# A change to a kernel

A Trainium2 kernel in Tile for eight cores. Each change is traced through the code before it is run; then its result is given, and at the end why.

## The inputs

From the reference program:

~~~python
kernel_name = 'mk_flamingo_gated_d1_seqx_r8_c4bdaf'
~~~

The reference program's inputs, by name, type and shape, before any split over the cores:

~~~text
x: bfloat16 [64, 64, 128]
ctx_1024: bfloat16 [64, 64, 128]
g_xattn: bfloat16 [1]
g_ffn: bfloat16 [1]
L0_ffn_shared_w1: bfloat16 [512, 128]
L0_ffn_shared_w2: bfloat16 [128, 512]
L0_ffn_experts_w1: bfloat16 [8, 512, 128]
L0_ffn_experts_w2: bfloat16 [8, 128, 512]
L0_ffn_gate_w: bfloat16 [8, 128]
~~~

## The kernel

This version passes the check below.

~~~python
import concourse.bass as bass
import concourse.tile as tile
from concourse import mybir
from concourse.replica_groups import get_dma_mask_from_physical, logical_to_physical_core_id
from concourse.libnrt import PhysicalAddress
F32 = mybir.dt.float32
BF16 = mybir.dt.bfloat16
ALU = mybir.AluOpType
ACT = mybir.ActivationFunctionType
ENG = mybir.EngineType
P = 128
TOK = 512
GROUPS = ((0, 1), (P, 2), (3 * P, 1))
NG = len(GROUPS)
NE = 8
NX = NE + 1
OWN = NE // 2
HID = 512
NJ = HID // P
LAG = 3
EPS = 1e-5
BATCH = 64
def input_shard_spec():
    return {
        "x": (("core_a", "core_b", "hbm"), None, None),
        "ctx_1024": (("core_a", "core_b", "hbm"), None, None),
        "L0_ffn_experts_w1": ("hbm", None, None),
        "L0_ffn_experts_w2": ("hbm", None, None),
    }
MINE = (1, 3, 5, 6)
MATE = (2, 4, 7, 8)
COLUMN = {e: c for c, e in enumerate(MINE + MATE)}
def kernel(tc, ins, outs):
    nc = tc.nc
    with (
        tc.sbuf_pool(name="const", bufs=1) as const,
        tc.sbuf_pool(name="work", bufs=1) as work,
        tc.sbuf_pool(name="hp", bufs=4) as hp,
        tc.psum_pool(name="pup", bufs=4) as pup,
        tc.psum_pool(name="pdn", bufs=3) as pdn,
        tc.psum_pool(name="ptr", bufs=1) as ptr,
    ):
        wT = [const.tile([P, 2, NJ, P], BF16, name=f"wT{e}") for e in range(NX)]
        recv = [work.tile([P, 8, nb, P], BF16, name=f"recv{g}") for g, (_, nb) in enumerate(GROUPS)]
        res = [work.tile([P, nb, P], BF16, name=f"res{g}") for g, (_, nb) in enumerate(GROUPS)]
        with tc.collective(replica_groups=[list(range(8))],
                           shared_outs=[r[:] for r in recv] + [wT[e][:] for e in MATE],
                           sems=2 * NG + OWN) as cc:
            with tc.manual_schedule(engines={ENG.PE, ENG.Activation, ENG.DVE, ENG.Pool, ENG.SP}):
                body(tc, nc, cc, ins, outs[0], const, work, hp, pup, pdn, ptr, wT, recv, res)
def body(tc, nc, cc, ins, out, const, work, hp, pup, pdn, ptr, wT, recv, res):
    def tokens(name, g):
        lo, nb = GROUPS[g]
        return ins[name].rearrange("b s d -> (b s) d")[lo:lo + nb * P].rearrange("(p b) d -> p b d", b=nb)
    xt = [work.tile([P, nb, P], BF16, name=f"xt{g}") for g, (_, nb) in enumerate(GROUPS)]
    kt = [work.tile([P, nb, P], BF16, name=f"kt{g}") for g, (_, nb) in enumerate(GROUPS)]
    gx = const.tile([P, 1], BF16, name="gx")
    gf = const.tile([P, 1], BF16, name="gf")
    gwt = const.tile([NE, P], BF16, name="gwt")
    nc.sync.dma_start(out=xt[0][:], in_=tokens("x", 0))
    nc.scalar.dma_start(out=kt[0][:], in_=tokens("ctx_1024", 0))
    nc.scalar.dma_start(out=kt[1][:], in_=tokens("ctx_1024", 1))
    nc.scalar.dma_start(out=xt[1][:], in_=tokens("x", 1))
    w1, w2 = {}, {}
    def load(which, first, n):
        dst, shape, name = ((w1, [P, n, NJ, P], "w1"), (w2, [P, n, HID], "w2"))[which]
        t = const.tile(shape, BF16, name=f"{name}_{first}")
        if first is None:
            src = (ins["L0_ffn_shared_w1"].rearrange("(p j) d -> p j d", j=NJ), ins["L0_ffn_shared_w2"][:, :])[which]
            nc.sync.dma_start(out=t[:, 0], in_=src)
            dst[0] = t[:, 0]
        else:
            nc.sync.dma_start(out=t[:], in_=(ew1[:, first:first + n], ew2[:, first:first + n])[which])
            for i in range(n):
                dst[MINE[first + i]] = t[:, i]
    ew1 = ins["L0_ffn_experts_w1"].rearrange("e (p j) d -> p e j d", j=NJ)
    ew2 = ins["L0_ffn_experts_w2"].rearrange("e d h -> d e h")
    load(0, 0, 1)
    load(0, None, 1)
    load(1, 0, 1)
    load(1, None, 1)
    nc.sync.dma_start(out=gwt[:], in_=ins["L0_ffn_gate_w"][:, :])
    load(0, 1, 1)
    load(1, 1, 1)
    load(0, 2, 2)
    nc.sync.dma_start(out=gf[:], in_=ins["g_ffn"][:].partition_broadcast(P))
    load(1, 2, 2)
    nc.sync.dma_start(out=xt[2][:], in_=tokens("x", 2))
    nc.sync.dma_start(out=kt[2][:], in_=tokens("ctx_1024", 2))
    ident = const.tile([P, P], BF16, name="ident")
    perm = const.tile([NE, NE], BF16, name="perm")
    perms = const.tile([NE, 2 * NE], BF16, name="perms")
    mhalf = const.tile([P, 2], F32, name="mhalf")
    tg = const.tile([P, 4], F32, name="tg")
    masks = {nb: const.tile([P, nb, nb, P], F32, name=f"mask{nb}") for nb in (1, 2)}
    zero = const.tile([P, P], BF16, name="zero")
    nc.vector.memset(ident[:], 0.0)
    nc.vector.memset(zero[:], 0.0)
    nc.gpsimd.affine_select(out=ident[:], in_=ident[:], compare_op=ALU.not_equal, fill=1.0,
                            base=0, pattern=[[-1, P]], channel_multiplier=1)
    nc.vector.memset(mhalf[:], -0.5)
    for nb in (1, 2):
        m, n = masks[nb], BATCH // nb
        nc.vector.memset(m[:], 0.0)
        for k in range(P // n):
            nc.vector.memset(m[k * n:k * n + n, :, :, k * n:k * n + n], 1.0)
    def triangle(nb):
        m = masks[nb]
        for b, c in ((0, slice(0, nb)), (1, slice(1, 2)), (1, slice(0, 1))):
            n = c.stop - c.start
            if b < nb:
                nc.gpsimd.affine_select(out=m[:, b, c], in_=m[:, b, c],
                                        compare_op=ALU.is_gt if (b, c.start) == (1, 0) else ALU.is_ge, fill=0.0,
                                        base=0, pattern=([[0, n]] if n > 1 else []) + [[1, P]],
                                        channel_multiplier=-1)
    triangle(1)
    nc.gpsimd.dma_start(out=gx[:], in_=ins["g_xattn"][:].partition_broadcast(P))
    nc.scalar.preload_act_table(ACT.Silu)
    st = {}
    both = lambda f: [f(g, nb) for g, (_, nb) in enumerate(GROUPS)]
    kT = both(lambda g, nb: work.tile([P, nb, P], BF16, name=f"kT{g}"))
    q = both(lambda g, nb: work.tile([P, nb, P], BF16, name=f"q{g}"))
    pT = both(lambda g, nb: work.tile([P, nb, nb, P], BF16, name=f"pT{g}"))
    x1 = both(lambda g, nb: work.tile([P, nb, P], F32, name=f"x1_{g}"))
    xn = both(lambda g, nb: work.tile([P, nb, P], BF16, name=f"xn{g}"))
    xT = both(lambda g, nb: work.tile([P, nb, P], BF16, name=f"xT{g}"))
    acc = both(lambda g, nb: work.tile([P, nb, P], F32, name=f"acc{g}"))
    gates = both(lambda g, nb: work.tile([P, nb, NE], F32, name=f"gates{g}"))
    tiles = lambda g: range(GROUPS[g][1])
    sps, aps, gtmp = {}, {}, {}
    def copy(eng, dst, src):
        (eng.copy if eng is nc.scalar else eng.tensor_copy)(dst, src)
    def stats(src, g, tag):
        nb = GROUPS[g][1]
        s6 = work.tile([P, nb, 6], F32, name=f"s6{tag}{g}")
        mv = work.tile([P, nb, 2], F32, name=f"mv{tag}{g}")
        rs = work.tile([P, nb], F32, name=f"rs{tag}{g}")
        for b in tiles(g):
            nc.vector.bn_stats(s6[:, b], src[:, b])
        for b in tiles(g):
            nc.vector.bn_aggr(mv[:, b], s6[:, b])
        nc.vector.tensor_scalar(rs[:], mv[:, :, 1], EPS, None, ALU.add)
        nc.gpsimd.tensor_tensor(rs[:], rs[:], mhalf[:, 0:nb], ALU.pow)
        st[tag, g] = mv, rs
    def norm(dst, src, g, tag, eng):
        mv, rs = st[tag, g]
        for b in tiles(g):
            eng.tensor_scalar(dst[:, b], src[:, b], mv[:, b, 0:1], rs[:, b:b + 1], ALU.subtract, ALU.mult)
    def warm(n):
        wps = pdn.tile([P, P], F32, name="dps")
        for _ in range(n):
            nc.tensor.matmul(wps[:], lhsT=zero[:], rhs=zero[:], start=True, stop=True)
    def prep(e, which, eng):
        tps = pup.tile([P, NJ, P], BF16, name="ups")
        src = w1[e] if which == 0 else w2[e].rearrange("d (p j) -> d j p", j=NJ)
        for j in range(NJ):
            nc.tensor.transpose(tps[:, j], src[:, j], ident[:])
        copy(eng, wT[e][:, which], tps[:])
    def keys(g, eng):
        kps = ptr.tile([P, GROUPS[g][1], P], BF16, name="tps")
        for b in tiles(g):
            nc.tensor.transpose(kps[:, b], kt[g][:, b], ident[:])
        copy(eng, kT[g][:], kps[:])
    def scores(g):
        nb = GROUPS[g][1]
        sps[g] = pup.tile([P, nb, nb, P], F32, name="ups")
        for b in tiles(g):
            nc.tensor.matmul(sps[g][:, b], lhsT=kT[g][:, b], rhs=kT[g][:], start=True, stop=True)
    def masked(g):
        nc.vector.tensor_tensor(pT[g][:], sps[g][:], masks[GROUPS[g][1]][:], ALU.mult)
    def attend(g):
        aps[g] = pdn.tile([P, GROUPS[g][1], P], F32, name="dps")
        for c in tiles(g):
            nc.tensor.matmul(aps[g][:, c], lhsT=ident[:], rhs=q[g][:, c], start=True, stop=False)
            for b in tiles(g):
                nc.tensor.matmul(aps[g][:, c], lhsT=pT[g][:, b, c], rhs=q[g][:, b],
                                 start=False, stop=(b == GROUPS[g][1] - 1))
    def residual(g):
        nc.vector.scalar_tensor_tensor(x1[g][:], aps[g][:], tg[:, 0:1], xt[g][:], ALU.mult, ALU.add)
    def transposed(g, eng):
        xps = ptr.tile([P, GROUPS[g][1], P], BF16, name="tps")
        for b in tiles(g):
            nc.tensor.transpose(xps[:, b], xn[g][:, b], ident[:])
        copy(eng, xT[g][:], xps[:])
    def gate_rows():
        gps = ptr.tile([P, NE], F32, name="tps")
        nc.tensor.matmul(gps[:], lhsT=gwt[:], rhs=perm[:], start=True, stop=True)
        gwT = const.tile([P, NE], BF16, name="gwT")
        nc.scalar.copy(gwT[:], gps[:])
        return gwT
    def top2(g):
        nb = GROUPS[g][1]
        lps = ptr.tile([P, nb, NE], F32, name="tps")
        for b in tiles(g):
            nc.tensor.matmul(lps[:, b], lhsT=xT[g][:, b], rhs=rows[0][:], start=True, stop=True)
        lg = work.tile([P, nb, NE], F32, name=f"lg{g}")
        m8 = work.tile([P, nb, 8], F32, name=f"m8{g}")
        df = work.tile([P, nb, 1], F32, name=f"df{g}")
        th = work.tile([P, nb, 1], F32, name=f"th{g}")
        nc.vector.tensor_copy(lg[:], lps[:])
        for b in tiles(g):
            nc.vector.max(m8[:, b], lg[:, b])
        nc.vector.tensor_tensor(df[:], m8[:, :, 0:1], m8[:, :, 1:2], ALU.subtract)
        nc.scalar.activation(th[:], df[:], ACT.Tanh, scale=0.5)
        gtmp[g] = lg, m8, th
    def softmax2(g):
        lg, m8, th = gtmp[g]
        nb = GROUPS[g][1]
        ga = work.tile([P, nb, 1], F32, name=f"ga{g}")
        gb = work.tile([P, nb, 1], F32, name=f"gb{g}")
        t1 = work.tile([P, nb, NE], F32, name=f"t1{g}")
        t2 = work.tile([P, nb, NE], F32, name=f"t2{g}")
        v = nc.vector
        v.tensor_scalar(ga[:], th[:], tg[:, 1:2], None, ALU.mult)
        v.tensor_scalar(gb[:], th[:], tg[:, 3:4], tg[:, 2:3], ALU.mult, ALU.add)
        for b in tiles(g):
            v.tensor_scalar(t1[:, b], lg[:, b], m8[:, b, 0:1], ga[:, b], ALU.is_ge, ALU.mult)
            v.tensor_scalar(t2[:, b], lg[:, b], m8[:, b, 1:2], gb[:, b], ALU.is_ge, ALU.mult)
        v.tensor_tensor(gates[g][:], t1[:], t2[:], ALU.add)
    def share(i):
        for arm in tc.SwitchCoreId([ENG.Pool], n=128):
            rank = arm.logical % 8
            half = rank % 2
            here, there = (logical_to_physical_core_id(arm.logical - rank + r) for r in (rank, rank ^ 1))
            if i == 0:
                nc.gpsimd.tensor_copy(perm[:], perms[:, OWN * half:OWN * half + NE])
            to = PhysicalAddress.from_phys(there, node_id=arm.node_id_4)
            cc.remote_dma(wT[MATE[i]][:], wT[MINE[i]][:], remote_sem=cc.sems[i], pid=to.pnc, routing_id=to.rid,
                          dma_engine_mask=get_dma_mask_from_physical(here, there))
            count = bin(get_dma_mask_from_physical(there, here)).count("1")
            cc.wait_inc(cc.sems[i], count, acquire=[wT[MATE[i]][:]])
    warm(20)
    stats(xt[0], 0, "a")
    triangle(2)
    for k in range(2):
        nc.gpsimd.tensor_copy(perms[:, k * NE:(k + 1) * NE], ident[0:NE, 0:NE])
    keys(0, nc.vector)
    warm(4)
    nc.scalar.activation(tg[:, 0:1], gx[:], ACT.Tanh)
    scores(0)
    norm(q[0], xt[0], 0, "a", nc.vector)
    prep(1, 0, nc.scalar)
    masked(0)
    attend(0)
    residual(0)
    prep(0, 0, nc.scalar)
    prep(1, 1, nc.scalar)
    stats(x1[0], 0, "b")
    keys(1, nc.vector)
    prep(0, 1, nc.vector)
    scores(1)
    prep(3, 0, nc.scalar)
    stats(xt[1], 1, "a")
    share(0)
    norm(xn[0], x1[0], 0, "b", nc.vector)
    prep(3, 1, nc.scalar)
    transposed(0, nc.vector)
    share(1)
    nc.scalar.activation(tg[:, 1:2], gf[:], ACT.Tanh)
    nc.vector.tensor_scalar(tg[:, 2:3], tg[:, 1:2], 0.5, None, ALU.mult)
    nc.vector.tensor_scalar(tg[:, 3:4], tg[:, 1:2], -0.5, None, ALU.mult)
    steps = []
    for g, (_, nb) in enumerate(GROUPS):
        steps += [(g, e, s) for e in range(NX) for s in range(nb)]
    first = [steps.index((g, 0, 0)) for g in range(NG)]
    hid, dps, rows = {}, {}, []
    def up(k):
        g, e, s = steps[k]
        nb = GROUPS[g][1]
        js = NJ // nb
        ups = pup.tile([P, js, nb * P], F32, name="ups")
        for j in range(js):
            nc.tensor.matmul(ups[:, j], lhsT=wT[e][:, 0, s * js + j], rhs=xT[g][:], start=True, stop=True)
        hid[k] = hp.tile([P, js, nb, P], BF16, name="hid")
        nc.scalar.activation(hid[k][:], ups[:], ACT.Silu)
    def down(k):
        g, e, s = steps[k]
        nb = GROUPS[g][1]
        js = NJ // nb
        if s == 0:
            dps[g, e] = [pdn.tile([P, nb, P], F32, name="dps")]
        d = dps[g, e][0]
        for b in tiles(g):
            for j in range(js):
                nc.tensor.matmul(d[:, b], lhsT=hid[k][:, j, b], rhs=wT[e][:, 1, s * js + j],
                                 start=(s == 0 and j == 0 and b == 0), stop=(s == nb - 1 and j == js - 1),
                                 skip_group_check=True)
        if s == nb - 1:
            for b in tiles(g):
                gate = tg[:, 1:2] if e == 0 else gates[g][:, b, COLUMN[e]:COLUMN[e] + 1]
                nc.vector.scalar_tensor_tensor(
                    (res if e == NX - 1 else acc)[g][:, b], d[:, b], gate,
                    (x1 if e == 0 else acc)[g][:, b], ALU.mult, ALU.add)
    def gated(g):
        top2(g)
        softmax2(g)
    hooks = {
        1: [lambda: rows.append(gate_rows()), lambda: norm(q[1], xt[1], 1, "a", nc.vector), lambda: masked(1)],
        2: [lambda: prep(MINE[2], 0, nc.scalar), lambda: top2(0)],
        3: [lambda: attend(1), lambda: residual(1), lambda: prep(MINE[3], 0, nc.scalar)],
        4: [lambda: stats(x1[1], 1, "b"), lambda: softmax2(0)],
        5: [lambda: prep(MINE[2], 1, nc.vector), lambda: share(2)],
        6: [lambda: prep(MINE[3], 1, nc.vector), lambda: share(3)],
        8: [lambda: norm(xn[1], x1[1], 1, "b", nc.vector)],
        9: [lambda: transposed(1, nc.scalar)],
        10: [lambda: top2(1)],
        11: [lambda: softmax2(1), lambda: keys(2, nc.scalar)],
        12: [lambda: stats(xt[2], 2, "a"), lambda: scores(2)],
        14: [lambda: norm(q[2], xt[2], 2, "a", nc.vector), lambda: masked(2)],
        15: [lambda: attend(2)],
        16: [lambda: residual(2)],
        17: [lambda: stats(x1[2], 2, "b")],
        20: [lambda: norm(xn[2], x1[2], 2, "b", nc.vector)],
        22: [lambda: transposed(2, nc.scalar)],
        24: [lambda: top2(2)],
        26: [lambda: softmax2(2)],
    }
    for k in range(len(steps) + LAG):
        for f in hooks.get(k, ()):
            f()
        if k < len(steps):
            up(k)
        if k >= LAG:
            down(k - LAG)
            for g in range(NG):
                if k - LAG + 1 == (first[g + 1] if g + 1 < NG else len(steps)):
                    gather(tc, nc, cc, out, recv, res, g)
def gather(tc, nc, cc, out, recv, res, g):
    near, far = cc.sems[OWN + 2 * g:OWN + 2 * g + 2]
    lo, nb = GROUPS[g]
    ov = out.rearrange("b s d -> (b s) d").rearrange("(r t) d -> r t d", t=TOK)[:, lo:lo + nb * P]
    ov = ov.rearrange("r (p b) d -> p r b d", b=nb)
    for arm in tc.SwitchCoreId([ENG.Pool, ENG.SP], n=128):
        rank = arm.logical % 8
        phys = [logical_to_physical_core_id(arm.logical - rank + r) for r in range(8)]
        engines = [0] + [get_dma_mask_from_physical(phys[r], phys[0]) for r in range(1, 8)]
        count = [bin(m).count("1") for m in engines]
        if rank == 0:
            cc.wait_entry_barrier(synchronizes=[recv[g][:]])
            nc.sync.dma_start(out=ov[:, 0], in_=res[g][:])
            cc.wait_inc(near, sum(count[1:4]), acquire=[recv[g][:, 1:4]])
            cc.wait_inc(far, sum(count[4:8]), acquire=[recv[g][:, 4:8]])
            nc.sync.dma_start(out=ov[:, 1:4], in_=recv[g][:, 1:4])
            nc.sync.dma_start(out=ov[:, 4:8], in_=recv[g][:, 4:8])
        else:
            root = PhysicalAddress.from_phys(phys[0], node_id=arm.node_id_4)
            cc.remote_dma(recv[g][:, rank], res[g][:], remote_sem=near if rank < 4 else far, pid=root.pnc,
                          routing_id=root.rid, dma_engine_mask=engines[rank])
~~~

## The check

Each version is built for the chip and then run in the instruction-level simulator with its race detector on. The run must end, and the outputs must be finite and agree with the reference within bounds. A version can fail by a data race, a semaphore race, a deadlock, NaN or inf, wrong values, a read of memory that it has not written, or a refusal by the build. The simulator fills memory that was never written with NaN and refuses most reads of bytes that still belong to an earlier tile. Tile gives a tile its slot at its first write; tiles of one tag take their slots in the order in which the code first writes them, while other ready work may be reordered; a deadlock over slots is found when the kernel is built.

## Change 1, to the kernel above

~~~diff
--- before.py
+++ after.py
@@ -9,17 +9,18 @@
 ACT = mybir.ActivationFunctionType
 ENG = mybir.EngineType
 P = 128
-TOK = 512
-GROUPS = ((0, 1), (P, 2), (3 * P, 1))
-NG = len(GROUPS)
+NT = 4
+BATCH = 64
 NE = 8
 NX = NE + 1
 OWN = NE // 2
+MINE = (1, 3, 5, 6)
+MATE = (2, 4, 7, 8)
+COLUMN = {e: c for c, e in enumerate(MINE + MATE)}
 HID = 512
 NJ = HID // P
 LAG = 3
 EPS = 1e-5
-BATCH = 64
 def input_shard_spec():
     return {
         "x": (("core_a", "core_b", "hbm"), None, None),
@@ -27,9 +28,6 @@
         "L0_ffn_experts_w1": ("hbm", None, None),
         "L0_ffn_experts_w2": ("hbm", None, None),
     }
-MINE = (1, 3, 5, 6)
-MATE = (2, 4, 7, 8)
-COLUMN = {e: c for c, e in enumerate(MINE + MATE)}
 def kernel(tc, ins, outs):
     nc = tc.nc
     with (
@@ -41,26 +39,24 @@
         tc.psum_pool(name="ptr", bufs=1) as ptr,
     ):
         wT = [const.tile([P, 2, NJ, P], BF16, name=f"wT{e}") for e in range(NX)]
-        recv = [work.tile([P, 8, nb, P], BF16, name=f"recv{g}") for g, (_, nb) in enumerate(GROUPS)]
-        res = [work.tile([P, nb, P], BF16, name=f"res{g}") for g, (_, nb) in enumerate(GROUPS)]
+        recv = [work.tile([P, 8, P], BF16, name=f"recv{t}") for t in range(NT)]
+        res = [work.tile([P, P], BF16, name=f"res{t}") for t in range(NT)]
         with tc.collective(replica_groups=[list(range(8))],
                            shared_outs=[r[:] for r in recv] + [wT[e][:] for e in MATE],
-                           sems=2 * NG + OWN) as cc:
+                           sems=2 * NT + OWN) as cc:
             with tc.manual_schedule(engines={ENG.PE, ENG.Activation, ENG.DVE, ENG.Pool, ENG.SP}):
                 body(tc, nc, cc, ins, outs[0], const, work, hp, pup, pdn, ptr, wT, recv, res)
 def body(tc, nc, cc, ins, out, const, work, hp, pup, pdn, ptr, wT, recv, res):
-    def tokens(name, g):
-        lo, nb = GROUPS[g]
-        return ins[name].rearrange("b s d -> (b s) d")[lo:lo + nb * P].rearrange("(p b) d -> p b d", b=nb)
-    xt = [work.tile([P, nb, P], BF16, name=f"xt{g}") for g, (_, nb) in enumerate(GROUPS)]
-    kt = [work.tile([P, nb, P], BF16, name=f"kt{g}") for g, (_, nb) in enumerate(GROUPS)]
+    xa = work.tile([P, NT, P], BF16, name="xa")
+    ka = work.tile([P, NT, P], BF16, name="ka")
+    xt = [xa[:, t] for t in range(NT)]
+    kt = [ka[:, t] for t in range(NT)]
     gx = const.tile([P, 1], BF16, name="gx")
     gf = const.tile([P, 1], BF16, name="gf")
     gwt = const.tile([NE, P], BF16, name="gwt")
-    nc.sync.dma_start(out=xt[0][:], in_=tokens("x", 0))
-    nc.scalar.dma_start(out=kt[0][:], in_=tokens("ctx_1024", 0))
-    nc.scalar.dma_start(out=kt[1][:], in_=tokens("ctx_1024", 1))
-    nc.scalar.dma_start(out=xt[1][:], in_=tokens("x", 1))
+    rows = {n: ins[n].rearrange("b s d -> (b s) d").rearrange("(t p) d -> p t d", p=P) for n in ("x", "ctx_1024")}
+    ew1 = ins["L0_ffn_experts_w1"].rearrange("e (p j) d -> p e j d", j=NJ)
+    ew2 = ins["L0_ffn_experts_w2"].rearrange("e d h -> d e h")
     w1, w2 = {}, {}
     def load(which, first, n):
         dst, shape, name = ((w1, [P, n, NJ, P], "w1"), (w2, [P, n, HID], "w2"))[which]
@@ -73,79 +69,63 @@
             nc.sync.dma_start(out=t[:], in_=(ew1[:, first:first + n], ew2[:, first:first + n])[which])
             for i in range(n):
                 dst[MINE[first + i]] = t[:, i]
-    ew1 = ins["L0_ffn_experts_w1"].rearrange("e (p j) d -> p e j d", j=NJ)
-    ew2 = ins["L0_ffn_experts_w2"].rearrange("e d h -> d e h")
+    nc.sync.dma_start(out=xa[:, 0:1], in_=rows["x"][:, 0:1])
+    nc.scalar.dma_start(out=ka[:, 0:1], in_=rows["ctx_1024"][:, 0:1])
+    nc.scalar.dma_start(out=ka[:, 1:], in_=rows["ctx_1024"][:, 1:])
     load(0, 0, 1)
     load(0, None, 1)
     load(1, 0, 1)
+    nc.sync.dma_start(out=xa[:, 1:], in_=rows["x"][:, 1:])
     load(1, None, 1)
-    nc.sync.dma_start(out=gwt[:], in_=ins["L0_ffn_gate_w"][:, :])
     load(0, 1, 1)
     load(1, 1, 1)
+    nc.sync.dma_start(out=gwt[:], in_=ins["L0_ffn_gate_w"][:, :])
     load(0, 2, 2)
-    nc.sync.dma_start(out=gf[:], in_=ins["g_ffn"][:].partition_broadcast(P))
     load(1, 2, 2)
-    nc.sync.dma_start(out=xt[2][:], in_=tokens("x", 2))
-    nc.sync.dma_start(out=kt[2][:], in_=tokens("ctx_1024", 2))
+    nc.scalar.dma_start(out=gf[:], in_=ins["g_ffn"][:].partition_broadcast(P))
+    nc.scalar.preload_act_table(ACT.Silu)
     ident = const.tile([P, P], BF16, name="ident")
+    zero = const.tile([P, P], BF16, name="zero")
+    mask = const.tile([P, P], F32, name="mask")
     perm = const.tile([NE, NE], BF16, name="perm")
     perms = const.tile([NE, 2 * NE], BF16, name="perms")
-    mhalf = const.tile([P, 2], F32, name="mhalf")
-    tg = const.tile([P, 4], F32, name="tg")
-    masks = {nb: const.tile([P, nb, nb, P], F32, name=f"mask{nb}") for nb in (1, 2)}
-    zero = const.tile([P, P], BF16, name="zero")
+    mhalf = const.tile([P, 1], F32, name="mhalf")
+    tg = const.tile([P, 3], F32, name="tg")
     nc.vector.memset(ident[:], 0.0)
     nc.vector.memset(zero[:], 0.0)
     nc.gpsimd.affine_select(out=ident[:], in_=ident[:], compare_op=ALU.not_equal, fill=1.0,
                             base=0, pattern=[[-1, P]], channel_multiplier=1)
     nc.vector.memset(mhalf[:], -0.5)
-    for nb in (1, 2):
-        m, n = masks[nb], BATCH // nb
-        nc.vector.memset(m[:], 0.0)
-        for k in range(P // n):
-            nc.vector.memset(m[k * n:k * n + n, :, :, k * n:k * n + n], 1.0)
-    def triangle(nb):
-        m = masks[nb]
-        for b, c in ((0, slice(0, nb)), (1, slice(1, 2)), (1, slice(0, 1))):
-            n = c.stop - c.start
-            if b < nb:
-                nc.gpsimd.affine_select(out=m[:, b, c], in_=m[:, b, c],
-                                        compare_op=ALU.is_gt if (b, c.start) == (1, 0) else ALU.is_ge, fill=0.0,
-                                        base=0, pattern=([[0, n]] if n > 1 else []) + [[1, P]],
-                                        channel_multiplier=-1)
-    triangle(1)
+    nc.vector.memset(mask[:], 0.0)
+    for k in range(0, P, BATCH):
+        nc.vector.memset(mask[k:k + BATCH, k:k + BATCH], 1.0)
+    nc.gpsimd.affine_select(out=mask[:], in_=mask[:], compare_op=ALU.is_ge, fill=0.0,
+                            base=0, pattern=[[1, P]], channel_multiplier=-1)
     nc.gpsimd.dma_start(out=gx[:], in_=ins["g_xattn"][:].partition_broadcast(P))
-    nc.scalar.preload_act_table(ACT.Silu)
-    st = {}
-    both = lambda f: [f(g, nb) for g, (_, nb) in enumerate(GROUPS)]
-    kT = both(lambda g, nb: work.tile([P, nb, P], BF16, name=f"kT{g}"))
-    q = both(lambda g, nb: work.tile([P, nb, P], BF16, name=f"q{g}"))
-    pT = both(lambda g, nb: work.tile([P, nb, nb, P], BF16, name=f"pT{g}"))
-    x1 = both(lambda g, nb: work.tile([P, nb, P], F32, name=f"x1_{g}"))
-    xn = both(lambda g, nb: work.tile([P, nb, P], BF16, name=f"xn{g}"))
-    xT = both(lambda g, nb: work.tile([P, nb, P], BF16, name=f"xT{g}"))
-    acc = both(lambda g, nb: work.tile([P, nb, P], F32, name=f"acc{g}"))
-    gates = both(lambda g, nb: work.tile([P, nb, NE], F32, name=f"gates{g}"))
-    tiles = lambda g: range(GROUPS[g][1])
-    sps, aps, gtmp = {}, {}, {}
+    st, sps, aps, gtmp = {}, {}, {}, {}
+    per_tile = lambda name, shape, dt: [work.tile(shape, dt, name=f"{name}{t}") for t in range(NT)]
+    kT = per_tile("kT", [P, P], BF16)
+    q = per_tile("q", [P, P], BF16)
+    pT = per_tile("pT", [P, P], BF16)
+    x1 = per_tile("x1_", [P, P], F32)
+    xn = per_tile("xn", [P, P], BF16)
+    xT = per_tile("xT", [P, P], BF16)
+    acc = per_tile("acc", [P, P], F32)
+    gates = per_tile("gates", [P, NE], F32)
     def copy(eng, dst, src):
         (eng.copy if eng is nc.scalar else eng.tensor_copy)(dst, src)
-    def stats(src, g, tag):
-        nb = GROUPS[g][1]
-        s6 = work.tile([P, nb, 6], F32, name=f"s6{tag}{g}")
-        mv = work.tile([P, nb, 2], F32, name=f"mv{tag}{g}")
-        rs = work.tile([P, nb], F32, name=f"rs{tag}{g}")
-        for b in tiles(g):
-            nc.vector.bn_stats(s6[:, b], src[:, b])
-        for b in tiles(g):
-            nc.vector.bn_aggr(mv[:, b], s6[:, b])
-        nc.vector.tensor_scalar(rs[:], mv[:, :, 1], EPS, None, ALU.add)
-        nc.gpsimd.tensor_tensor(rs[:], rs[:], mhalf[:, 0:nb], ALU.pow)
-        st[tag, g] = mv, rs
-    def norm(dst, src, g, tag, eng):
-        mv, rs = st[tag, g]
-        for b in tiles(g):
-            eng.tensor_scalar(dst[:, b], src[:, b], mv[:, b, 0:1], rs[:, b:b + 1], ALU.subtract, ALU.mult)
+    def stats(src, t, tag):
+        s6 = work.tile([P, 6], F32, name=f"s6{tag}{t}")
+        mv = work.tile([P, 2], F32, name=f"mv{tag}{t}")
+        rs = work.tile([P, 1], F32, name=f"rs{tag}{t}")
+        nc.vector.bn_stats(s6[:], src)
+        nc.vector.bn_aggr(mv[:], s6[:])
+        nc.vector.tensor_scalar(rs[:], mv[:, 1:2], EPS, None, ALU.add)
+        nc.gpsimd.tensor_tensor(rs[:], rs[:], mhalf[:], ALU.pow)
+        st[tag, t] = mv, rs
+    def norm(dst, src, t, tag):
+        mv, rs = st[tag, t]
+        nc.vector.tensor_scalar(dst, src, mv[:, 0:1], rs[:], ALU.subtract, ALU.mult)
     def warm(n):
         wps = pdn.tile([P, P], F32, name="dps")
         for _ in range(n):
@@ -156,67 +136,58 @@
         for j in range(NJ):
             nc.tensor.transpose(tps[:, j], src[:, j], ident[:])
         copy(eng, wT[e][:, which], tps[:])
-    def keys(g, eng):
-        kps = ptr.tile([P, GROUPS[g][1], P], BF16, name="tps")
-        for b in tiles(g):
-            nc.tensor.transpose(kps[:, b], kt[g][:, b], ident[:])
-        copy(eng, kT[g][:], kps[:])
-    def scores(g):
-        nb = GROUPS[g][1]
-        sps[g] = pup.tile([P, nb, nb, P], F32, name="ups")
-        for b in tiles(g):
-            nc.tensor.matmul(sps[g][:, b], lhsT=kT[g][:, b], rhs=kT[g][:], start=True, stop=True)
-    def masked(g):
-        nc.vector.tensor_tensor(pT[g][:], sps[g][:], masks[GROUPS[g][1]][:], ALU.mult)
-    def attend(g):
-        aps[g] = pdn.tile([P, GROUPS[g][1], P], F32, name="dps")
-        for c in tiles(g):
-            nc.tensor.matmul(aps[g][:, c], lhsT=ident[:], rhs=q[g][:, c], start=True, stop=False)
-            for b in tiles(g):
-                nc.tensor.matmul(aps[g][:, c], lhsT=pT[g][:, b, c], rhs=q[g][:, b],
-                                 start=False, stop=(b == GROUPS[g][1] - 1))
-    def residual(g):
-        nc.vector.scalar_tensor_tensor(x1[g][:], aps[g][:], tg[:, 0:1], xt[g][:], ALU.mult, ALU.add)
-    def transposed(g, eng):
-        xps = ptr.tile([P, GROUPS[g][1], P], BF16, name="tps")
-        for b in tiles(g):
-            nc.tensor.transpose(xps[:, b], xn[g][:, b], ident[:])
-        copy(eng, xT[g][:], xps[:])
+    def keys(t, eng):
+        kps = ptr.tile([P, P], BF16, name="tps")
+        nc.tensor.transpose(kps[:], kt[t], ident[:])
+        copy(eng, kT[t][:], kps[:])
+    def scores(t):
+        sps[t] = pdn.tile([P, P], F32, name="dps")
+        nc.tensor.matmul(sps[t][:], lhsT=kT[t][:], rhs=kT[t][:], start=True, stop=True)
+    def masked(t):
+        nc.vector.tensor_tensor(pT[t][:], sps[t][:], mask[:], ALU.mult)
+    def attend(t):
+        aps[t] = pdn.tile([P, P], F32, name="dps")
+        nc.tensor.matmul(aps[t][:], lhsT=ident[:], rhs=q[t][:], start=True, stop=False)
+        nc.tensor.matmul(aps[t][:], lhsT=pT[t][:], rhs=q[t][:], start=False, stop=True)
+    def residual(t):
+        nc.vector.scalar_tensor_tensor(x1[t][:], aps[t][:], tg[:, 0:1], xt[t], ALU.mult, ALU.add)
+    def transposed(t, eng):
+        xps = ptr.tile([P, P], BF16, name="tps")
+        nc.tensor.transpose(xps[:], xn[t][:], ident[:])
+        copy(eng, xT[t][:], xps[:])
     def gate_rows():
         gps = ptr.tile([P, NE], F32, name="tps")
         nc.tensor.matmul(gps[:], lhsT=gwt[:], rhs=perm[:], start=True, stop=True)
         gwT = const.tile([P, NE], BF16, name="gwT")
         nc.scalar.copy(gwT[:], gps[:])
-        return gwT
-    def top2(g):
-        nb = GROUPS[g][1]
-        lps = ptr.tile([P, nb, NE], F32, name="tps")
-        for b in tiles(g):
-            nc.tensor.matmul(lps[:, b], lhsT=xT[g][:, b], rhs=rows[0][:], start=True, stop=True)
-        lg = work.tile([P, nb, NE], F32, name=f"lg{g}")
-        m8 = work.tile([P, nb, 8], F32, name=f"m8{g}")
-        df = work.tile([P, nb, 1], F32, name=f"df{g}")
-        th = work.tile([P, nb, 1], F32, name=f"th{g}")
+        gtmp["w"] = gwT
+    def top2(t):
+        lps = ptr.tile([P, NE], F32, name="tps")
+        nc.tensor.matmul(lps[:], lhsT=xT[t][:], rhs=gtmp["w"][:], start=True, stop=True)
+        lg = work.tile([P, NE], F32, name=f"lg{t}")
+        m8 = work.tile([P, 8], F32, name=f"m8{t}")
+        df = work.tile([P, 1], F32, name=f"df{t}")
+        th = work.tile([P, 1], F32, name=f"th{t}")
         nc.vector.tensor_copy(lg[:], lps[:])
-        for b in tiles(g):
-            nc.vector.max(m8[:, b], lg[:, b])
-        nc.vector.tensor_tensor(df[:], m8[:, :, 0:1], m8[:, :, 1:2], ALU.subtract)
+        nc.vector.max(m8[:], lg[:])
+        nc.vector.tensor_tensor(df[:], m8[:, 0:1], m8[:, 1:2], ALU.subtract)
         nc.scalar.activation(th[:], df[:], ACT.Tanh, scale=0.5)
-        gtmp[g] = lg, m8, th
-    def softmax2(g):
-        lg, m8, th = gtmp[g]
-        nb = GROUPS[g][1]
-        ga = work.tile([P, nb, 1], F32, name=f"ga{g}")
-        gb = work.tile([P, nb, 1], F32, name=f"gb{g}")
-        t1 = work.tile([P, nb, NE], F32, name=f"t1{g}")
-        t2 = work.tile([P, nb, NE], F32, name=f"t2{g}")
+        gtmp[t] = lg, m8, th
+    def softmax2(t):
+        lg, m8, th = gtmp[t]
+        ga = work.tile([P, 1], F32, name=f"ga{t}")
+        gb = work.tile([P, 1], F32, name=f"gb{t}")
+        t1 = work.tile([P, NE], F32, name=f"t1{t}")
+        t2 = work.tile([P, NE], F32, name=f"t2{t}")
+        wide = lambda a: a.broadcast_to([P, NE])
         v = nc.vector
-        v.tensor_scalar(ga[:], th[:], tg[:, 1:2], None, ALU.mult)
-        v.tensor_scalar(gb[:], th[:], tg[:, 3:4], tg[:, 2:3], ALU.mult, ALU.add)
-        for b in tiles(g):
-            v.tensor_scalar(t1[:, b], lg[:, b], m8[:, b, 0:1], ga[:, b], ALU.is_ge, ALU.mult)
-            v.tensor_scalar(t2[:, b], lg[:, b], m8[:, b, 1:2], gb[:, b], ALU.is_ge, ALU.mult)
-        v.tensor_tensor(gates[g][:], t1[:], t2[:], ALU.add)
+        v.tensor_tensor(t1[:], lg[:], wide(m8[:, 0:1]), ALU.is_ge)
+        v.tensor_tensor(ga[:], th[:], tg[:, 1:2], ALU.mult)
+        v.tensor_tensor(t2[:], lg[:], wide(m8[:, 1:2]), ALU.is_ge)
+        v.scalar_tensor_tensor(gb[:], ga[:], -0.5, tg[:, 2:3], ALU.mult, ALU.add)
+        v.tensor_tensor(t1[:], t1[:], wide(ga[:]), ALU.mult)
+        v.tensor_tensor(t2[:], t2[:], wide(gb[:]), ALU.mult)
+        v.tensor_tensor(gates[t][:], t1[:], t2[:], ALU.add)
     def share(i):
         for arm in tc.SwitchCoreId([ENG.Pool], n=128):
             rank = arm.logical % 8
@@ -229,120 +200,96 @@
                           dma_engine_mask=get_dma_mask_from_physical(here, there))
             count = bin(get_dma_mask_from_physical(there, here)).count("1")
             cc.wait_inc(cc.sems[i], count, acquire=[wT[MATE[i]][:]])
+    V, A = nc.vector, nc.scalar
     warm(20)
     stats(xt[0], 0, "a")
-    triangle(2)
     for k in range(2):
         nc.gpsimd.tensor_copy(perms[:, k * NE:(k + 1) * NE], ident[0:NE, 0:NE])
-    keys(0, nc.vector)
+    keys(0, V)
     warm(4)
     nc.scalar.activation(tg[:, 0:1], gx[:], ACT.Tanh)
     scores(0)
-    norm(q[0], xt[0], 0, "a", nc.vector)
-    prep(1, 0, nc.scalar)
+    norm(q[0][:], xt[0], 0, "a")
+    prep(1, 0, A)
     masked(0)
     attend(0)
     residual(0)
-    prep(0, 0, nc.scalar)
-    prep(1, 1, nc.scalar)
-    stats(x1[0], 0, "b")
-    keys(1, nc.vector)
-    prep(0, 1, nc.vector)
+    prep(0, 0, A)
+    prep(1, 1, A)
+    stats(x1[0][:], 0, "b")
+    keys(1, V)
+    prep(0, 1, A)
     scores(1)
-    prep(3, 0, nc.scalar)
+    prep(3, 0, A)
+    share(0)
+    norm(xn[0][:], x1[0][:], 0, "b")
+    transposed(0, V)
     stats(xt[1], 1, "a")
-    share(0)
-    norm(xn[0], x1[0], 0, "b", nc.vector)
-    prep(3, 1, nc.scalar)
-    transposed(0, nc.vector)
-    share(1)
     nc.scalar.activation(tg[:, 1:2], gf[:], ACT.Tanh)
     nc.vector.tensor_scalar(tg[:, 2:3], tg[:, 1:2], 0.5, None, ALU.mult)
-    nc.vector.tensor_scalar(tg[:, 3:4], tg[:, 1:2], -0.5, None, ALU.mult)
-    steps = []
-    for g, (_, nb) in enumerate(GROUPS):
-        steps += [(g, e, s) for e in range(NX) for s in range(nb)]
-    first = [steps.index((g, 0, 0)) for g in range(NG)]
-    hid, dps, rows = {}, {}, []
+    steps = [(t, e) for t in range(NT) for e in range(NX)]
+    hid, dps = {}, {}
     def up(k):
-        g, e, s = steps[k]
-        nb = GROUPS[g][1]
-        js = NJ // nb
-        ups = pup.tile([P, js, nb * P], F32, name="ups")
-        for j in range(js):
-            nc.tensor.matmul(ups[:, j], lhsT=wT[e][:, 0, s * js + j], rhs=xT[g][:], start=True, stop=True)
-        hid[k] = hp.tile([P, js, nb, P], BF16, name="hid")
+        t, e = steps[k]
+        ups = pup.tile([P, NJ, P], F32, name="ups")
+        for j in range(NJ):
+            nc.tensor.matmul(ups[:, j], lhsT=wT[e][:, 0, j], rhs=xT[t][:], start=True, stop=True)
+        hid[k] = hp.tile([P, NJ, P], BF16, name="hid")
         nc.scalar.activation(hid[k][:], ups[:], ACT.Silu)
     def down(k):
-        g, e, s = steps[k]
-        nb = GROUPS[g][1]
-        js = NJ // nb
-        if s == 0:
-            dps[g, e] = [pdn.tile([P, nb, P], F32, name="dps")]
-        d = dps[g, e][0]
-        for b in tiles(g):
-            for j in range(js):
-                nc.tensor.matmul(d[:, b], lhsT=hid[k][:, j, b], rhs=wT[e][:, 1, s * js + j],
-                                 start=(s == 0 and j == 0 and b == 0), stop=(s == nb - 1 and j == js - 1),
-                                 skip_group_check=True)
-        if s == nb - 1:
-            for b in tiles(g):
-                gate = tg[:, 1:2] if e == 0 else gates[g][:, b, COLUMN[e]:COLUMN[e] + 1]
-                nc.vector.scalar_tensor_tensor(
-                    (res if e == NX - 1 else acc)[g][:, b], d[:, b], gate,
-                    (x1 if e == 0 else acc)[g][:, b], ALU.mult, ALU.add)
-    def gated(g):
-        top2(g)
-        softmax2(g)
-    hooks = {
-        1: [lambda: rows.append(gate_rows()), lambda: norm(q[1], xt[1], 1, "a", nc.vector), lambda: masked(1)],
-        2: [lambda: prep(MINE[2], 0, nc.scalar), lambda: top2(0)],
-        3: [lambda: attend(1), lambda: residual(1), lambda: prep(MINE[3], 0, nc.scalar)],
-        4: [lambda: stats(x1[1], 1, "b"), lambda: softmax2(0)],
-        5: [lambda: prep(MINE[2], 1, nc.vector), lambda: share(2)],
-        6: [lambda: prep(MINE[3], 1, nc.vector), lambda: share(3)],
-        8: [lambda: norm(xn[1], x1[1], 1, "b", nc.vector)],
-        9: [lambda: transposed(1, nc.scalar)],
-        10: [lambda: top2(1)],
-        11: [lambda: softmax2(1), lambda: keys(2, nc.scalar)],
-        12: [lambda: stats(xt[2], 2, "a"), lambda: scores(2)],
-        14: [lambda: norm(q[2], xt[2], 2, "a", nc.vector), lambda: masked(2)],
-        15: [lambda: attend(2)],
-        16: [lambda: residual(2)],
-        17: [lambda: stats(x1[2], 2, "b")],
-        20: [lambda: norm(xn[2], x1[2], 2, "b", nc.vector)],
-        22: [lambda: transposed(2, nc.scalar)],
-        24: [lambda: top2(2)],
-        26: [lambda: softmax2(2)],
-    }
+        t, e = steps[k]
+        d = pdn.tile([P, P], F32, name="dps")
+        for j in range(NJ):
+            nc.tensor.matmul(d[:], lhsT=hid[k][:, j], rhs=wT[e][:, 1, j], start=(j == 0), stop=(j == NJ - 1))
+        gate = tg[:, 1:2] if e == 0 else gates[t][:, COLUMN[e]:COLUMN[e] + 1]
+        nc.vector.scalar_tensor_tensor((res if e == NX - 1 else acc)[t][:], d[:], gate,
+                                       (x1 if e == 0 else acc)[t][:], ALU.mult, ALU.add)
+    hooks = {k: [] for k in range(len(steps) + LAG)}
+    for t in range(1, NT):
+        z = NX * (t - 1)
+        if t > 1:
+            hooks[z] += [lambda t=t: keys(t, A), lambda t=t: stats(xt[t], t, "a")]
+            hooks[z + 1] += [lambda t=t: scores(t)]
+        hooks[z + 2] += [lambda t=t: norm(q[t][:], xt[t], t, "a"), lambda t=t: masked(t)]
+        hooks[z + 3] += [lambda t=t: attend(t)]
+        hooks[z + 4] += [lambda t=t: residual(t)]
+        hooks[z + 5] += [lambda t=t: stats(x1[t][:], t, "b")]
+        hooks[z + 7] += [lambda t=t: norm(xn[t][:], x1[t][:], t, "b")]
+        hooks[z + 8] += [lambda t=t: transposed(t, A)]
+    for t in range(NT):
+        z = NX * t
+        hooks[z + 1] += [lambda t=t: top2(t)]
+        hooks[z + 3] += [lambda t=t: softmax2(t)]
+    hooks[0] += [lambda: prep(3, 1, A), lambda: share(1)]
+    hooks[1] = [gate_rows] + hooks[1] + [lambda: prep(MINE[2], 0, A)]
+    hooks[2] += [lambda: prep(MINE[3], 0, A)]
+    hooks[3] += [lambda: prep(MINE[2], 1, V), lambda: share(2)]
+    hooks[4] += [lambda: prep(MINE[3], 1, A), lambda: share(3)]
     for k in range(len(steps) + LAG):
-        for f in hooks.get(k, ()):
+        for f in hooks[k]:
             f()
         if k < len(steps):
             up(k)
         if k >= LAG:
             down(k - LAG)
-            for g in range(NG):
-                if k - LAG + 1 == (first[g + 1] if g + 1 < NG else len(steps)):
-                    gather(tc, nc, cc, out, recv, res, g)
-def gather(tc, nc, cc, out, recv, res, g):
-    near, far = cc.sems[OWN + 2 * g:OWN + 2 * g + 2]
-    lo, nb = GROUPS[g]
-    ov = out.rearrange("b s d -> (b s) d").rearrange("(r t) d -> r t d", t=TOK)[:, lo:lo + nb * P]
-    ov = ov.rearrange("r (p b) d -> p r b d", b=nb)
+            if (k - LAG + 1) % NX == 0:
+                gather(tc, nc, cc, out, recv, res, (k - LAG) // NX)
+def gather(tc, nc, cc, out, recv, res, t):
+    near, far = cc.sems[OWN + 2 * t:OWN + 2 * t + 2]
+    ov = out.rearrange("b s d -> (b s) d").rearrange("(r t p) d -> t p r d", t=NT, p=P)[t]
     for arm in tc.SwitchCoreId([ENG.Pool, ENG.SP], n=128):
         rank = arm.logical % 8
         phys = [logical_to_physical_core_id(arm.logical - rank + r) for r in range(8)]
         engines = [0] + [get_dma_mask_from_physical(phys[r], phys[0]) for r in range(1, 8)]
         count = [bin(m).count("1") for m in engines]
         if rank == 0:
-            cc.wait_entry_barrier(synchronizes=[recv[g][:]])
-            nc.sync.dma_start(out=ov[:, 0], in_=res[g][:])
-            cc.wait_inc(near, sum(count[1:4]), acquire=[recv[g][:, 1:4]])
-            cc.wait_inc(far, sum(count[4:8]), acquire=[recv[g][:, 4:8]])
-            nc.sync.dma_start(out=ov[:, 1:4], in_=recv[g][:, 1:4])
-            nc.sync.dma_start(out=ov[:, 4:8], in_=recv[g][:, 4:8])
+            cc.wait_entry_barrier(synchronizes=[recv[t][:]])
+            nc.sync.dma_start(out=ov[:, 0], in_=res[t][:])
+            cc.wait_inc(near, sum(count[1:4]), acquire=[recv[t][:, 1:4]])
+            cc.wait_inc(far, sum(count[4:8]), acquire=[recv[t][:, 4:8]])
+            nc.sync.dma_start(out=ov[:, 1:4], in_=recv[t][:, 1:4])
+            nc.sync.dma_start(out=ov[:, 4:8], in_=recv[t][:, 4:8])
         else:
             root = PhysicalAddress.from_phys(phys[0], node_id=arm.node_id_4)
-            cc.remote_dma(recv[g][:, rank], res[g][:], remote_sem=near if rank < 4 else far, pid=root.pnc,
+            cc.remote_dma(recv[t][:, rank], res[t][:], remote_sem=near if rank < 4 else far, pid=root.pnc,
                           routing_id=root.rid, dma_engine_mask=engines[rank])
~~~

### Trace

1. Hunks, in order.
 - Constants: `GROUPS`, `NG` and `TOK` go; `NT = 4` arrives, `MINE/MATE/COLUMN` move up.
 - `recv`/`res` become four tiles each; `sems=2 * NT + OWN`.
 - Inputs: `xa`, `ka` are [128,4,128] tiles, with `xt[t]`, `kt[t]` as slices; the DMA order changes, and `gf` moves to the scalar queue.
 - Constants: one `mask`, `mhalf` [P,1], `tg` [P,3]; `triangle` goes.
 - Per-tile buffers, `stats`, `norm`: lose the `b` dimension.
 - `keys/scores/attend/transposed/top2`: single tile; `scores` moves from tag `ups` (pup) to `dps` (pdn).
 - `softmax2`: broadcast `tensor_tensor` operations replace `tensor_scalar`.
 - Prologue: `prep(0, 1, A)`, `share(1)` and `prep(3, 1)` move, `stats(xt[1])` follows `share(0)`.
 - `steps`, `up`, `down`, `hooks`: 36 steps of one tile.
 - `gather`: four calls, new output view.

2. Token order. Does the new view match on both ends? Input `"(t p) d -> p t d"` gives token t·128+p. Output `"(r t p) d -> t p r d"` with `[t]` gives r·512+t·128+p at [p, r]. These agree. `ov[:, 0]` is [128,128] against `res[t]`; `ov[:, 1:4]` is [128,3,128] against `recv[t][:, 1:4]`.

3. Mask. Sequences are 64 tokens and tokens are now consecutive in every tile, so each tile holds two sequences. The memsets put 1.0 at [0:64,0:64] and [64:128,64:128]; `affine_select` keeps column − partition ≥ 0. The old `masks[1]` had n = 64, base 0, `is_ge`, the same contents. `pT[s, tq]` is the lhsT, so output row tq sums s ≤ tq. Values hold for all four tiles; the interleaved two-block mask is no longer needed.

4. First writes before reads. `xa[:, 0:1]` is loaded before `stats(xt[0])`; `xa[:, 1:]` and `ka[:, 1:]` cover slices 1..3, and all are issued ahead of the compute. `gf` is written on the scalar DMA queue before `tg[:, 1:2]`. `tg` columns 0, 1, 2 are all written; is column 3 still read? `gb` now uses `ga * -0.5 + tg[:, 2:3]`, so no reader remains.

5. Gate arithmetic, with T = tanh(gf), h = tanh(df/2). ga = hT; gb = −0.5hT + 0.5T. The top expert passes both comparisons: ga + gb = T(0.5+0.5h). The second gets T(0.5−0.5h). Old gb was h·(−0.5T)+0.5T, equal. The operands of `wide(...)` are [P,1] SBUF columns read with a repeat; both inputs start at partition 0, so the Trainium skill's two-input quadrant hang on the Vector engine has no instance here. The printed lines do not define `broadcast_to`; nothing shown contradicts it.

6. PSUM slots. Pools hold 4+3+1 = 8 banks; `ups` is 4·128·4 = 2048 bytes, one bank. Does moving `scores` into the three `dps` slots close a cycle? Prologue order of `dps`: warm, warm, scores(0), attend(0), scores(1). The fourth, attend(0), takes the first warm's slot, which PE has finished with; scores(1) takes the second's.
 Loop: scores(1) is read by `masked(1)` at k=2; attend(1) is written at k=3 and read at k=4; down(0) opens at k=3 and ends with its own vector read. Peak is two live.
 Middle trip, t=2, z=9: k=10 scores(2), down(7); k=11 masked(2), down(8); k=12 attend(2), down(9); k=13 residual(2). Again at most two live before a third is requested. Every reader that frees a slot stands in the code before the third later request, so no wait points forward.

7. Tag `tps`, one slot. Loop order: gate_rows and top2(0) at k=1, transposed(1) at 8, keys(2) at 9, top2(1) at 10, transposed(2) at 17. Each is copied out within its own function, before the next. In `hooks[1]` gate_rows stands first, so `gtmp["w"]` exists for top2(0); the later `hooks[1]` reassignment retains the old list. `perm` comes from `share(0)` in the prologue.

8. Tag `hid`, four slots: up(3) writes the fourth before down(0); up(4) needs hid[0], read by down(0) at k=3. Last trip: up(35) at k=35, down(35) at k=38; hooks have keys 0..38.

9. Step dependencies. t=1, z=0: norm q and masked at 2, attend 3, residual 4, stats 5, norm 7, transposed 8; up(9) reads `xT[1]`. t=3, z=18: keys 18, transposed 26; up(27) follows. `top2(t)` at 9t+1, `softmax2(t)` at 9t+3; down of e=1 runs at 9t+4 and reads `gates[t]` afterwards. e=0 uses `tg[:, 1:2]` and `x1[t]`. All are traced before use.

10. Expert weights. `share(0)` follows prep(1,0) and prep(1,1). `share(1)` at k=0 follows prep(3,0) and `prep(3, 1, A)`. Expert 5: prep at 1 and 3, share(2) at 3, up(5) at 5. Expert 6: 2 and 4, share(3) at 4, up(6) at 6. Received experts 2, 4, 7, 8 are first read at k=2, 4, 7, 8, after the `acquire=[wT[MATE[i]][:]]` of shares in the prologue, k=0, 3, 4.

11. Cross-core hang. Pool waits in share(0) before the `pow` of `stats(xt[1])`. Could the partner need that value before sending? For data its send needs only prep(1,·), whose transposes and copies precede. Later sends need preps on PE, ACT and DVE; share(2) needs ACT to pass th for top2(0), fed by xn[0], whose `pow` stands before share(0). Both partners send then wait, so it closes. Rank 0's gather(0) waits at k=11 for ranks 1..7, none of which waits on rank 0's later work; shares ended at k=4.

12. Semaphores: shares use 0..3, gathers 4+2t and 5+2t up to 11; the allocation is 8+4 = 12. Each has one use, with `count` summed per source, and `recv[t]`/`res[t]` are separate tiles, so no increment can meet another gather's wait. The inside of `wait_entry_barrier` is not shown; it is called once per gather as a distinct region.

13. Accumulation. `down` starts at j==0 and stops at j==3 in a tile owning its bank; `attend` starts with the identity matmul. In `up`, four groups share a bank, and `start` clears bits over the whole bank per the Trainium skill's PSUM page, but each group is one matmul, so nothing that must still accumulate is lost.

14. Weighing. No fault was found. The riskiest new access is `scores` in the `dps` ring; `masked(t)` one step later, before a third slot is asked for, closes it. Residual doubt is the unseen `broadcast_to` and the fourth barrier wait. The forecast is a pass.

Verdict before the run: it passes the check (chance of passing: 88 in 100).

### Result

The version passed the check.

## Why change 1 passed

A near version deadlocked:

~~~text
concourse.bass_interp.DeadlockException: Deadlock detected!
Tile tps_687 (needed by I-688, InstMatmult from kernel.py::156) is waiting for a slot of tag 'tps' (without tag= or offset=, a tile's tag is its name) of pool 'ptr' (bufs=1); all of that tag's slots are held by tps_293.
If the tiles on a line above must be live at the same time, raise bufs= for their tag or give some of them another tag.
Core 0, ins I-689, InstTensorCopy from kernel.py::116 deadlocked waiting for instruction I-688, InstMatmult from kernel.py::156 to complete in instruction I-689
[cut]
~~~

From that version to this one:

~~~diff
--- before.py
+++ after.py
@@ -142,10 +142,10 @@
         copy(eng, kT[t][:], kps[:])
     def scores(t):
-        sps[t] = ptr.tile([P, P], F32, name="tps")
+        sps[t] = pdn.tile([P, P], F32, name="dps")
         nc.tensor.matmul(sps[t][:], lhsT=kT[t][:], rhs=kT[t][:], start=True, stop=True)
     def masked(t):
         nc.vector.tensor_tensor(pT[t][:], sps[t][:], mask[:], ALU.mult)
     def attend(t):
-        aps[t] = ptr.tile([P, P], F32, name="tps")
+        aps[t] = pdn.tile([P, P], F32, name="dps")
         nc.tensor.matmul(aps[t][:], lhsT=ident[:], rhs=q[t][:], start=True, stop=False)
         nc.tensor.matmul(aps[t][:], lhsT=pT[t][:], rhs=q[t][:], start=False, stop=True)
~~~

The easiest place to break was the PSUM slot of `scores(1)`. It is written in the prologue, but its reader `masked(1)` waits until `hooks[2]`. In between, `transposed(0, V)`, `gate_rows` and `top2(0)` each ask for a `tps` slot.

This version puts the scores in `pdn.tile([P, P], F32, name="dps")`, a ring of three. Between `scores(1)` and `masked(1)` no `dps` tile is requested, since `attend(1)` and `down(0)` come at k=3. Later, `masked(t)` and `residual(t)` free their slots before the third following request.

The near version wrote `ptr.tile([P, P], F32, name="tps")`, with one slot. Its message says tps_687 waits while tps_293 holds every slot, and that a TensorCopy waits for I-688. The pair is `transposed(0, V)` waiting for the slot of `scores(1)`. Counted on from the diff's header, line 156 is the `nc.tensor.transpose` in `transposed`, whose first call is `transposed(0, V)`; the `tps` request just before it in the code is that of `scores(1)`. Its copy also precedes `masked(1)` on the vector queue, so the release stands behind the waiter.

The rule comes from the message and the check's text: slots of one tag are taken in code order, and a slot is free only after its tile's readers. A likely second cycle, not run: `hooks[10]` has `scores(2)` before `top2(1)`, while `masked(2)` is in `hooks[11]`.

On a chip. No chip run of this version is shown, and a pass in the simulator leaves that open.

The trace in hindsight. Step 6 decided it, with step 7 showing that every remaining `tps` tile is copied out in its own function.

Step 1 is false in "`prep(0, 1, A)`, `share(1)` and `prep(3, 1)` move": `prep(0, 1, ...)` keeps its place and only changes engine.

Step 11 is false in "Pool waits in share(0)" and "Both partners send then wait" as far as they mean the `wait_inc`: by default it executes nothing and holds no engine; later accesses to the `acquire=` buffers wait.

Step 14 is false for t=1 in "`masked(t)` one step later": `scores(1)` is in the prologue and `masked(1)` at k=2, though no `dps` request falls between.

Steps 5 and 12 rested on the unseen `broadcast_to` and `wait_entry_barrier`; the pass settles both for the simulator only.

To carry over. When a change moves a PSUM tile to another tag, list in code order every request for that tag between the tile's write and its last reader, and check that the slots outnumber the tiles still unread, counting readers queued behind a waiting instruction.
